# A change to a kernel

A Trainium2 kernel in raw Bass. Each change is traced through the code before it is run; then its result is given, and at the end why.

## The inputs

From the reference program:

~~~python
kernel_name = 'mk_recurrent_d1_jaxref_r4_8e75fa'
~~~

The reference program's inputs, by name, type and shape:

~~~text
L0_attn_x: float32 [8, 1024, 256]
L0_attn_Wq: float32 [256, 256]
L0_attn_Wk: float32 [256, 256]
L0_attn_Wv: float32 [256, 256]
L0_attn_Wo: float32 [256, 256]
L0_attn_rel_emb: float32 [32, 16]
L0_ffn_router_weight: float32 [8, 256]
L0_ffn_gate_up_proj: float32 [8, 512, 256]
L0_ffn_down_proj: float32 [8, 256, 256]
~~~

## The kernel

This version passes the check below. Parts that the changes do not touch are left out, as marked.

~~~python
from contextlib import ExitStack
import concourse.bass as bass
from concourse import mybir
F32 = mybir.dt.float32
BF16 = mybir.dt.bfloat16
I32 = mybir.dt.int32
U32 = mybir.dt.uint32
ALU = mybir.AluOpType
ACT = mybir.ActivationFunctionType
AX = mybir.AxisListType
P = 128
B, S, D = 8, 1024, 256
H, HD = 16, 16
G = 4
NG = H // G
T = S // P
NT = B * T
KD = D // P
E, F = 8, 256
NU = B * NG
EPS = 1e-5
BIG = 1.0e30
LOWEST = -3.0e38
NBUCKET = 32
NREL = 2 * P + P
QCAP = B * S
NX = 2 * B * S // P + E
DUMMY = E * QCAP
NROW = DUMMY + E * P
QTERM = (0, 0, 0, 1, 1, 2)
KTERM = (0, 1, 2, 0, 1, 0)
NTERM = len(QTERM)
KROWS = NTERM * HD
MROWS = 3
def ahead(nc, ctx, prefix, shapes):
    tensors = {name: ctx.enter_context(nc.sbuf_tensor(prefix + name, shape, F32))
               for name, shape in shapes.items()}
    return {"loaded": ctx.enter_context(nc.semaphore(prefix + "loaded")), **tensors}
def phase_a(nc, x, cst, ffn, att, xs, xT_dram, slots_dram, dl_dram, fvec_dram, frow_dram, tab, unused):
    with ExitStack() as ctx:
        def sb(name, shape, dt=F32):
            return ctx.enter_context(nc.sbuf_tensor("a_" + name, shape, dt))
        def sem(name):
            return ctx.enter_context(nc.semaphore("a_" + name))
        ps = ctx.enter_context(nc.psum_tensor("a_ps", [P, 8, 512], F32))
# ... lines 46 to 121 left out
        CST = 16 * 7
        def pairs(eng, body):
            for j in range(2):
                body(0, j, False)
            with eng.Fori(1, B // 2 - 1) as i:
                for j in range(2):
                    body(i, j, False)
            for j in range(2):
                body(B // 2 - 1, j, j == 1)
# ... lines 131 to 137 left out
            def load(blk, j):
                sp.dma_start(xb[:, j], x[bass.ds(blk * S, S), :].rearrange("(t p) d -> p t d", p=P)
                             ).then_inc(x_loaded[j], 16)
            def store(blk, j):
                sp.wait_ge(xT_ready, blk * 4 + 4)
                sp.dma_start(xT_dram[bass.ds(blk, 1)].rearrange("o p k s -> (o p) k s"),
                             xT[:, j]).then_inc(xT_stored[j], 16)
                sp.wait_ge(slot_ready, blk + 1)
                sp.dma_start(slots_dram[bass.ds(blk, 1)].rearrange("o p s -> (o p) s"),
                             slot[:, j]).then_inc(slot_stored[j], 16)
                sp.dma_start(dl_dram[bass.ds(blk, 1)].rearrange("o p s -> (o p) s"),
                             dl[:, j]).then_inc(slot_stored[j], 16)
# ... lines 150 to 156 left out
            def for_later(blk):
                sp.dma_start(ffn["wgu"][:, bass.ds(blk, 1)], cst["wgu"][:, bass.ds(blk, 1)]).then_inc(ffn["loaded"], 16)
                sp.dma_start(ffn["wd"][:, bass.ds(blk, 1)], cst["wd"][:, bass.ds(blk, 1)]).then_inc(ffn["loaded"], 16)
                share = 2 * H // B
                sp.dma_start(frow_dram[bass.ds(blk * share, share)],
                             fvec_dram[bass.ds(blk * share, share), :].unsqueeze(1).to_broadcast([share, P, NREL])
                             ).then_inc(f_stored, 16)
# ... lines 164 to 186 left out
            def scatter(blk, j):
                pool.wait_ge(xn_ready, blk * T + T)
                pool.wait_ge(slot_ready, blk + 1)
                pool.sem_inc(ppassed, 1)
                for c in range(2):
                    for t in range(T):
                        nc.gpsimd.indirect_dma_start(
                            xs[:, :], bass.IndirectOffsetOnAxis(ap=slot[:, j, c * T + t:c * T + t + 1], axis=0),
                            xn[:, j, t, :], None).then_inc(scattered[j], 16)
# ... lines 196 to 208 left out
        def _(act):
            def root(blk):
                act.wait_ge(var_ready, blk + 1)
                nc.scalar.activation(sd[:], var[:], ACT.Sqrt).then_inc(sd_ready, 1)
            root(0)
            def block_(i, j, last):
                blk = i * 2 + j
                if not isinstance(i, int) or i:
                    act.wait_ge(xT_stored[j], i * 16)
                for c in range(4):
                    act.wait_ge(xnT_psum, blk * 4 + c + 1)
                    nc.scalar.copy(xT[:, j, :, c * 256:(c + 1) * 256],
                                   ps[:, c % 2, :].rearrange("p (k s) -> p k s", k=KD)
                                   ).then_inc(xT_ready, 1)
                    if c == 2 and not last:
                        root(blk + 1)
            pairs(act, block_)
        @block.vector
        def _(v):
            n = [0]
            V = nc.vector
            def seq(ins):
                ins.then_inc(dve, 1)
                n[0] += 1
                v.wait_ge(dve, base[0] + n[0])
                return ins
# ... lines 235 to 351 left out
        def _(pe):
            M = nc.tensor
# ... lines 354 to 392 left out
def phase_b(nc, cst, ffn, att, frow_dram, xs, ys, tab):
    U = 4
    with ExitStack() as ctx:
        def sb(name, shape, dt=F32):
            return ctx.enter_context(nc.sbuf_tensor("b_" + name, shape, dt))
        def sem(name):
            return ctx.enter_context(nc.semaphore("b_" + name))
        ps = ctx.enter_context(nc.psum_tensor("b_ps", [P, 8, 512], F32))
# ... lines 401 to 421 left out
        def fixed(t):
            return isinstance(t, int)
        def loop(eng, body):
            for j in range(U):
                body(0, j)
            with eng.Fori(1, NX // U - 1) as i:
                for j in range(U):
                    body(i, j)
            for j in range(U):
                body(NX // U - 1, j)
# ... lines 432 to 434 left out
            def body(i, j):
                t = i * U + j
                if not fixed(t) or t >= U:
                    sp.wait_ge(xT_psum, t - U + 1)
                row = nc.sync.value_load(tab[0:1, 0, bass.ds(t, 1)], min_val=0, max_val=NROW - P)
                sp.dma_start(xt[:, j, :], xs[bass.ds(row, P), :]).then_inc(x_loaded[j], 16)
# ... lines 441 to 456 left out
        def _(pool):
            def body(i, j):
                t = i * U + j
                pool.wait_ge(y_ready, t + 1)
                pool.dma_start(ys[bass.ds(t * P, P), :], y[:, j % 2, :]).then_inc(y_stored[j % 2], 16)
            loop(pool, body)
            for n in range(2):
                pool.wait_ge(y_stored[n], 16 * (NX // 2))
        @block.tensor
        def _(pe):
            M = nc.tensor
            pe.wait_ge(ffn["loaded"], 16 * 2 * E)
            def transpose_x(i, jj):
                t, j = i * U + jj, jj % U
                pe.wait_ge(x_loaded[j], (i + jj // U) * 16 + 16)
                if not fixed(t) or t >= 2:
                    pe.wait_ge(xT_ready, t - 1)
                for k in range(KD):
                    ins = M.transpose(xt_ps[:, j % 2, k * P:(k + 1) * P], xt[:, j, k * P:(k + 1) * P], ident[:])
                ins.then_inc(xT_psum, 1)
            def gate_up(t, j, e):
                pe.wait_ge(xT_ready, t + 1)
                if not fixed(t) or t >= 2:
                    pe.wait_ge(h_ready, t - 1)
                for k in range(KD):
                    ins = M.matmul(gu_ps[:, j % 2, :], xT[:, j % 2, k, :],
                                   wgu[:, bass.ds(e, 1), k, :].rearrange("p o n -> p (o n)"),
                                   start=(k == 0), stop=(k == KD - 1))
                ins.then_inc(gu_psum, 1)
            def transpose_h(t, j):
                pe.wait_ge(h_ready, t + 1)
                if not fixed(t) or t >= 2:
                    pe.wait_ge(hT_ready, t - 1)
                for k in range(KD):
                    ins = M.transpose(ht_ps[:, j % 2, k * P:(k + 1) * P], h[:, j % 2, k * P:(k + 1) * P], ident[:])
                ins.then_inc(hT_psum, 1)
            def down(t, j, e):
                pe.wait_ge(hT_ready, t + 1)
                if not fixed(t) or t >= 2:
                    pe.wait_ge(y_ready, t - 1)
                for k in range(KD):
                    ins = M.matmul(y_ps[:, j % 2, 0:D], hT[:, j % 2, k, :],
                                   wd[:, bass.ds(e, 1), k, :].rearrange("p o n -> p (o n)"),
                                   start=(k == 0), stop=(k == KD - 1))
                ins.then_inc(y_psum, 1)
            def expert(t):
                return nc.tensor.value_load(tab[0:1, 1, bass.ds(t, 1)], min_val=0, max_val=E - 1)
            def body(i, j):
                t = i * U + j
                if not fixed(t) or t < NX - 1:
                    transpose_x(i, j + 1)
                gate_up(t, j, expert(t))
                if not fixed(t) or t >= 1:
                    transpose_h(t - 1, (j - 1) % U)
                if not fixed(t) or t >= 2:
                    down(t - 2, (j - 2) % U, expert(t - 2))
# ... lines 513 to 518 left out
        def _(act):
            def copy_x(t, j):
                act.wait_ge(xT_psum, t + 1)
                if not fixed(t) or t >= 2:
                    act.wait_ge(gu_psum, t - 1)
                nc.scalar.copy(xT[:, j % 2].rearrange("p k s -> p (k s)"),
                               xt_ps[:, j % 2, 0:D]).then_inc(xT_ready, 1)
            def tanh(t, j):
                act.wait_ge(gu_psum, t + 1)
                if not fixed(t) or t >= 2:
                    act.wait_ge(ga_ready, t - 1)
                nc.scalar.activation(th[:, j % 2, :], gu_ps[:, j % 2, 0:F], ACT.Tanh,
                                     scale=0.5).then_inc(th_ready, 1)
            def copy_h(t, j):
                act.wait_ge(hT_psum, t + 1)
                if not fixed(t) or t >= 2:
                    act.wait_ge(y_psum, t - 1)
                nc.scalar.copy(hT[:, j % 2].rearrange("p k s -> p (k s)"),
                               ht_ps[:, j % 2, 0:F]).then_inc(hT_ready, 1)
            def body(i, j):
                t = i * U + j
                if not fixed(t) or t < NX - 1:
                    copy_x(t + 1, (j + 1) % U)
                tanh(t, j)
                if not fixed(t) or t >= 1:
                    copy_h(t - 1, (j - 1) % U)
# ... lines 545 to 548 left out
        def _(v):
            V = nc.vector
            def swiglu(t, j):
                v.wait_ge(th_ready, t + 1)
                V.scalar_tensor_tensor(out=ga[:, j % 2, :], in0=th[:, j % 2, :], scalar=1.0,
                                       in1=gu_ps[:, j % 2, 0:F], op0=ALU.add, op1=ALU.mult).then_inc(ga_ready, 1)
                v.wait_ge(ga_ready, t + 1)
                if not fixed(t) or t >= 2:
                    v.wait_ge(hT_psum, t - 1)
                V.tensor_tensor(h[:, j % 2, :], gu_ps[:, j % 2, F:2 * F], ga[:, j % 2, :],
                                ALU.mult).then_inc(h_ready, 1)
            def copy_y(i, jj):
                t, j = i * U + jj, jj % U
                v.wait_ge(y_psum, t + 1)
                if not fixed(t) or t >= 2:
                    v.wait_ge(y_stored[j % 2], (i * (U // 2) + jj // 2) * 16)
                V.tensor_copy(y[:, j % 2, :], y_ps[:, j % 2, 0:D]).then_inc(y_ready, 1)
            def body(i, j):
                t = i * U + j
                swiglu(t, j)
                if not fixed(t) or t >= 2:
                    copy_y(i, j - 2)
# ... lines 571 to 573 left out
def phase_c(nc, att, xT_dram, part_dram, ctx_dram, slots_dram, dl_dram, unused, ys, gate_dram):
    with ExitStack() as ctx:
        def sb(name, shape, dt=F32):
            return ctx.enter_context(nc.sbuf_tensor("c_" + name, shape, dt))
        def sem(name):
            return ctx.enter_context(nc.semaphore("c_" + name))
        ps = ctx.enter_context(nc.psum_tensor("c_ps", [P, 8, 512], F32))
        NS = 3
        st_ps = [ps[:, n, :] for n in range(NS)]
        o_ps = ps[:, 3:5].rearrange("p b n -> p (b n)")
        NR = 3
        ring = [ps[:, 5 + n, :] for n in range(NR)]
        PS = 2 * G
        ident, wqkv, cos, sin = att["ident"], att["wqkv"], att["cos"], att["sin"]
        tables = att["bias"][:].rearrange("p (h c) r -> p h c r", c=2)
        bias, biasT = tables[:, :, 0], tables[:, :, 1]
        xT = sb("xT", [P, KD, S])
        qst = sb("qst", [P, NG, G, S], BF16)
        kst = sb("kst", [P, NG, G, S], BF16)
        vst = sb("vst", [P, NG, T, G, 2 * HD])
        qkf = sb("qkf", [P, T, 2 * G * HD])
        ra = sb("ra", [P, T // 2, 2 * G * HD])
        rb = sb("rb", [P, T // 2, 2 * G * HD])
        qk = qkf
        part = [sb(f"part{n}", [P, S], BF16) for n in range(3)]
        rest = sb("rest", [P, S])
        mp = sb("mp", [P, G * T, 3])
        mx = sb("mx", [P, G * T])
        mpart = [sb(f"mpart{n}", [G * T, P], BF16) for n in range(3)]
        mr = sb("mr", [G * T, P])
        prob = sb("prob", [P, PS, S])
        oT = sb("oT", [P, S])
        rs = sb("rs", [P, T * G])
        cn = sb("cn", [P, 2, T, G * HD])
        TU = NT // NU
        slot = sb("slot", [P, B, 2 * T], U32)
        yf = sb("yf", [P, B, 2 * T])
        yg = sb("yg", [P, B, 2 * T])
        dl = sb("dl", [P, B, T])
        ex = sb("ex", [P, B, T])
        w1 = sb("w1", [P, B, T])
        w2 = sb("w2", [P, B, T])
        yrow = sb("yrow", [P, NU, 2, TU])
        yw = sb("yw", [P, NU, 2, TU])
        row_now = sb("row_now", [P, 2, TU], U32)
        w_now = sb("w_now", [P, 2, TU])
        y = sb("y", [P, 2, TU, D])
        z = sb("z", [P, TU, D])
        kones = sem("kones")
        vones = sem("vones")
        mp_set = sem("mp_set")
        passed = sem("passed")
        x_loaded = sem("x_loaded")
        ring_full = sem("ring_full")
        qkf_ready = sem("qkf_ready")
        v_ready = sem("v_ready")
        rope_step = sem("rope_step")
        qk_ready = sem("qk_ready")
        p0_ready = sem("p0_ready")
        flat_ready = sem("flat_ready")
        rest_ready = sem("rest_ready")
        p1_ready = sem("p1_ready")
        p2_ready = sem("p2_ready")
        part_stored = sem("part_stored")
        stack_loaded = [sem(f"stack_loaded{n}") for n in range(2)]
        max_done = sem("max_done")
        mx_ready = sem("mx_ready")
        mr_ready = sem("mr_ready")
        m_ready = sem("m_ready")
        m_loaded = sem("m_loaded")
        st_full = sem("st_full")
        biased = sem("biased")
        exped = sem("exped")
        pv_done = sem("pv_done")
        oT_ready = sem("oT_ready")
        o_ready = sem("o_ready")
        rs_ready = sem("rs_ready")
        cn_ready = sem("cn_ready")
        cn_stored = [sem(f"cn_stored{n}") for n in range(2)]
        NW = 3 + 2 * H
        tab_loaded = sem("tab_loaded")
        w_step = sem("w_step")
        y_step = sem("y_step")
        yrow_ready = sem("yrow_ready")
        now_ready = sem("now_ready")
        y_loaded = sem("y_loaded")
        z_step = sem("z_step")
        z_ready = sem("z_ready")
        th_ready = sem("th_ready")
        g_ready = sem("g_ready")
        g_stored = sem("g_stored")
        NSTACK = 6
        def max_items():
            out = []
            for qt in range(T):
                last = (qt + 1) * P
                near = min(last, 512)
                per = 512 // near
                for h0 in range(0, G, per):
                    out.append(("near", qt, h0, per, last - near, near))
                far = last - near
                if far:
                    per = 512 // far if far <= 256 else 1
                    for h0 in range(0, G, per):
                        out.append(("far", qt, h0, per, 0, far))
            return out
        MAXI = max_items()
        NMAX = len(MAXI)
        PROJ = [("proj", p) for p in range(T // 2)]
        QKT = [("qkT", c) for c in range(2)]
        PIECES = [(kt, h, c, min(S - kt * P, c + 512))
                  for kt in range(T) for h in range(G) for c in range(0, S - kt * P, 512)]
        NP = len(PIECES)
        UPTO = [sum(1 for p in PIECES if p[0] <= kt) for kt in range(T)]
        assert NP % NS == 0
        PV = [(kt, max(kt * P, c), c + 512) for kt in range(T) for c in (0, 512) if kt * P < c + 512]
        NPV = len(PV)
        PV_UPTO = [sum(1 for p in PV if p[0] <= kt) for kt in range(T)]
        OWN = []
        for kt in range(T):
            for h in range(G):
                OWN += [("piece", q, p) for q, p in enumerate(PIECES) if p[:2] == (kt, h)]
                if kt and h in (1, 2):
                    OWN += [("pv", *p) for p in [p for p in PV if p[0] == kt - 1][h - 1:h]]
        MAX_AT = (0, 0, 0, 0, 0, 2, 3, 3, 5, 7, 9, 10, 12, 13, 14, 15, 19, 19, 21, 23, 24, 24, 27, 29,
                  31, 32, 32, 34, 37, 38, 39, 39, 44, 44, 46, 48, 50, 51)
        QKT_AT = (9, 13)
        PROJ_AT = (19, 29, 44, 50)
        MT_AT = 55
        P1_AT = 18
        END_AT = (2, 5, 6)
        GATE_AT = 50
        START = -3
        assert len(MAX_AT) == NMAX
        def plan(u):
            fixed = isinstance(u, int)
            todo = []
            if not fixed or -1 <= u < NU - 1:
                todo += [*zip(MAX_AT, MAXI), (MT_AT, ("mT",))]
            if not fixed or -2 <= u < NU - 2:
                todo += [*zip(QKT_AT, QKT)]
            if not fixed or u < NU - 3:
                todo += [*zip(PROJ_AT, PROJ)]
            if fixed and u < 0:
                late = [("ring", it) for _, it in todo if it not in QKT + PROJ]
                early = [("ring", it) for _, it in todo if it in QKT + PROJ]
                split = [("p1", c) for c in range(2)] if u > START else []
                return early + split + late
            out = []
            for n in range(len(OWN) + 1):
                here = [("ring", it) for at, it in todo if at == n]
                if n == 0 and (not fixed or u >= 1):
                    ring_here = len(here)
                    for at, step in reversed([*zip(END_AT, ("last", "back", "norm"))]):
                        here.insert(min(at, ring_here), (step,))
                out += here
                if n == P1_AT and any(it in QKT for _, it in todo):
                    out += [("p1", 0), ("p1", 1)]
                out += [("step", *st) for st in OWN[n:n + 1]]
            return [st[1:] if st[0] == "step" else st for st in out]
        plans = {u: plan(u) for u in [*range(START, 1), 1, NU - 3, NU - 2, NU - 1]}
        def plan_of(u):
            return plans[u if isinstance(u, int) and u in plans else 1]
        def ring_of(u):
            return [st[1] for st in plan_of(u) if st[0] == "ring"]
        NI = len(ring_of(1))
        assert NI % NR == 0 and all(len(ring_of(u)) == NI for u in (-1, 0, 1))
        NFILL = sum(len(ring_of(u)) for u in range(START, -1))
        def ring_no(u, r):
            if isinstance(u, int) and u < -1:
                return sum(len(ring_of(w)) for w in range(START, u)) + r
            short = NI - len(ring_of(NU - 3)) if isinstance(u, int) and u == NU - 2 else 0
            return u * NI + (NI + NFILL - short + r)
        def bank_no(u, r):
            return ring_no(u if isinstance(u, int) else 1, r) % NR
        def run(eng, body):
            for u in range(START, NG):
                body(u, u // NG, u % NG)
            with eng.Fori(1, B - 1) as i:
                for j in range(NG):
                    body(i * NG + j, i, j)
            for j in range(NG):
                body(NU - NG + j, B - 1, j)
        def steps(u):
            r = 0
            for st in plan_of(u):
                if st[0] == "ring":
                    st = (*st, r)
                    r += 1
                yield st
        def later(u, n):
            return not isinstance(u, int) or u >= n
        block = ctx.enter_context(nc.Block())
        @block.sync
        def _(sp):
            def load_x(b):
                if later(b, 1):
                    sp.wait_ge(v_ready, b * NG * (T // 2))
                sp.dma_start(xT[:], xT_dram[bass.ds(b, 1)].rearrange("o p k s -> (o p) k s")
                             ).then_inc(x_loaded, 16)
            def load_stacks(u, j):
                for n, ready in enumerate((p0_ready, p1_ready, p2_ready)):
                    sp.wait_ge(ready, u * 2 + 2)
                    sp.dma_start(part_dram[n], part[n][:]).then_inc(part_stored, 16)
                sp.wait_ge(part_stored, u * 48 + 48)
                half = G * HD * S
                for stack, terms, at in ((qst, QTERM, 0), (kst, KTERM, half)):
                    t = 0
                    while t < NTERM:
                        step = terms[t + 1] - terms[t] if t + 1 < NTERM else 0
                        n = 1
                        while step >= 0 and t + n < NTERM and terms[t + n] - terms[t + n - 1] == step:
                            n += 1
                        src = bass.AP(tensor=part_dram.tensor, offset=terms[t] * 2 * half + at,
                                      ap=[[step * 2 * half, n], [G * S, HD], [1, G * S]])
                        sp.dma_start(stack[t * HD:(t + n) * HD, j % NG].rearrange("p h s -> p (h s)"),
                                     src).then_inc(stack_loaded[j % 2], 16)
                        t += n
            def load_m(u, j):
                sp.wait_ge(m_ready, u * 3 + 3)
                for n in range(3):
                    sp.dma_start(qst[KROWS + n:KROWS + n + 1, j % NG, :, :].rearrange("o h (q i) -> o (h q) i", i=P),
                                 mpart[n][:]).then_inc(m_loaded, 16)
            def store(u, j, b):
                sp.wait_ge(cn_ready, u + 1)
                sp.dma_start(ctx_dram[bass.ds(b * S, S), j * G * HD:(j + 1) * G * HD]
                             .rearrange("(t p) d -> p t d", p=P), cn[:, j % 2]).then_inc(cn_stored[j % 2], 16)
            load_x(0)
            sp.dma_start(slot[:], slots_dram.rearrange("b p s -> p b s")).then_inc(tab_loaded, 16)
            sp.dma_start(dl[:], dl_dram.rearrange("b p s -> p b s")).then_inc(tab_loaded, 16)
            def body(u, i, j):
                items = ring_of(u)
                if later(u, 1):
                    store(u - 1, (j - 1) % NG, i if j else i - 1)
                if QKT[0] in items:
                    if later(u, -1):
                        sp.wait_ge(stack_loaded[(j + 1) % 2], (i * 2 + (j + 1) // 2 + 1) * 16 * NSTACK)
                    load_stacks(u + 2, (j + 2) % NG)
                if later(u, 0):
                    store_gate(u)
                if MAXI[0] in items:
                    load_m(u + 1, (j + 1) % NG)
                if j == 0 and not (isinstance(i, int) and i == B - 1):
                    load_x(i + 1)
            def store_gate(u):
                sp.wait_ge(g_ready, u + 1)
                sp.dma_start(gate_dram[bass.ds(u * TU * P, TU * P), :].rearrange("(t p) d -> p t d", p=P),
                             z[:]).then_inc(g_stored, 16)
            run(sp, body)
            sp.wait_ge(g_stored, 16 * NU)
            store(NU - 1, NG - 1, B - 1)
            for n in range(2):
                sp.wait_ge(cn_stored[n], 16 * (NU // 2))
        @block.tensor
        def _(pe):
            M = nc.tensor
            def take(u, r):
                k = 0
                if r >= NR:
                    it = ring_of(u)[r - NR]
                elif isinstance(u, int) and u == START:
                    return
                else:
                    prev = ring_of(u - 1) if isinstance(u, int) else ring_of(1)
                    it, k = prev[len(prev) - NR + r], -1
                if it[0] == "proj":
                    pe.wait_ge(v_ready, (u + (3 + k)) * (T // 2) + (it[1] + 1))
                elif it[0] == "qkT":
                    pe.wait_ge(flat_ready, (u + (2 + k)) * 2 + (it[1] + 1))
                elif it[0] == "mT":
                    pe.wait_ge(mr_ready, (u + (1 + k)) + 1)
                else:
                    pe.wait_ge(max_done, (u + (1 + k)) * NMAX + (MAXI.index(it) + 1))
            def proj(i, j, p, bank):
                if p == 0 and j % NG == 0:
                    pe.wait_ge(x_loaded, (i + j // NG) * 16 + 16)
                for t in range(2):
                    for k in range(KD):
                        ins = M.matmul(bank[:, t * 256:t * 256 + 3 * G * HD],
                                       xT[:, k, (2 * p + t) * P:(2 * p + t + 1) * P],
                                       wqkv[:, k, j % NG, :], start=(k == 0), stop=(k == KD - 1))
                ins.then_inc(ring_full, 1)
            def qkT(u, c, bank):
                pe.wait_ge(qk_ready, u * 2 + c + 1)
                for t in range(4):
                    ins = M.transpose(bank[:, t * P:(t + 1) * P], qk[:, 4 * c + t, :], ident[:])
                ins.then_inc(ring_full, 1)
            def maxi(u, i, j, it, bank):
                if it == MAXI[0]:
                    pe.wait_ge(stack_loaded[j % 2], (i * 2 + (j // 2 + 1)) * (16 * NSTACK))
                kind, qt, h0, per, k0, keys = it
                for h in range(h0, h0 + per):
                    c = (h - h0) * keys
                    ins = M.matmul(bank[:, c:c + keys], qst[0:KROWS, j % NG, h, qt * P:(qt + 1) * P],
                                   kst[0:KROWS, j % NG, h, k0:k0 + keys], start=True, stop=True)
                ins.then_inc(ring_full, 1)
            def mT(u, bank):
                pe.wait_ge(mx_ready, u + 1)
                M.transpose(bank[0:G * T, 0:P], mx[:], ident[:]).then_inc(ring_full, 1)
            def piece(u, j, q, kt, h, c, e):
                if isinstance(u, int) and u == 0 and q == 0:
                    pe.wait_ge(kones, 1)
                    pe.wait_ge(vones, 2)
                if q == 0:
                    pe.wait_ge(m_loaded, u * 48 + 48)
                if later(u, 1) or q >= NS:
                    pe.wait_ge(exped, u * NP + q - NS + 1)
                M.matmul(st_ps[q % NS][:, 0:e - c], kst[0:KROWS + MROWS, j, h, kt * P:(kt + 1) * P],
                         qst[0:KROWS + MROWS, j, h, kt * P + c:kt * P + e],
                         start=True, stop=True).then_inc(st_full, 1)
            def pv(u, g, kt, c0, c1):
                pe.wait_ge(exped, u * NP + UPTO[kt])
                if kt == 0 and c0 == 0 and later(u, 1):
                    pe.wait_ge(cn_ready, u)
                for h in range(G):
                    ins = M.matmul(o_ps[32 * h:32 * h + 32, c0:c1], vst[:, g, kt, h, :],
                                   prob[:, (kt * G + h) % PS, c0 - kt * P:c1 - kt * P],
                                   start=(kt == 0), stop=(kt == (3 if c1 == 512 else T - 1)))
                ins.then_inc(pv_done, 1)
            def back(u):
                pe.wait_ge(oT_ready, u + 1)
                for t in range(T):
                    ins = M.transpose(o_ps[:, t * P:(t + 1) * P], oT[:, t * P:(t + 1) * P], ident[:])
                ins.then_inc(o_ready, 1)
            def body(u, i, j):
                for st in steps(u):
                    if st[0] == "piece":
                        piece(u, j, st[1], *st[2])
                    elif st[0] == "pv":
                        pv(u, j, *st[1:])
                    elif st[0] == "last":
                        pv(u - 1, (j - 1) % NG, *PV[-1])
                    elif st[0] == "back":
                        back(u - 1)
                    elif st[0] == "ring":
                        it, r = st[1:]
                        bank = ring[bank_no(u, r)]
                        take(u, r)
                        if it[0] == "proj":
                            proj(i, j + 3, it[1], bank)
                        elif it[0] == "qkT":
                            qkT(u + 2, it[1], bank)
                        elif it[0] == "mT":
                            mT(u + 1, bank)
                        else:
                            maxi(u + 1, i, j + 1, it, bank)
            pe.wait_ge(att["loaded"], 16 * NW)
            run(pe, body)
            pv(NU - 1, NG - 1, *PV[-1])
            back(NU - 1)
        @block.vector
        def _(v):
            V = nc.vector
            V.memset(mp[:], LOWEST).then_inc(mp_set, 1)
            v.wait_ge(mp_set, 1)
            V.memset(kst[KROWS:KROWS + MROWS].rearrange("p a h s -> p (a h s)"), 1.0).then_inc(kones, 1)
            v.wait_ge(tab_loaded, 32)
            V.tensor_copy(yf[:], slot[:]).then_inc(y_step, 1)
            v.wait_ge(y_step, 1)
            for e in range(1, E):
                V.tensor_scalar(yg[:], slot[:], float(e * QCAP), None, ALU.is_ge).then_inc(y_step, 1)
                v.wait_ge(y_step, 2 * e)
                V.scalar_tensor_tensor(out=yf[:], in0=yg[:], scalar=unused[:, e - 1:e], in1=yf[:],
                                       op0=ALU.mult, op1=ALU.subtract, reverse1=True).then_inc(y_step, 1)
                v.wait_ge(y_step, 2 * e + 1)
            for c in range(2):
                V.tensor_copy(yrow[:, :, c, :].rearrange("p (b j) t -> p b j t", b=B),
                              yf[:, :, c * T:(c + 1) * T].rearrange("p b (j t) -> p b j t", t=TU)
                              ).then_inc(yrow_ready, 1)
            v.wait_ge(w_step, 1)
            V.tensor_scalar(w2[:], ex[:], 1.0, None, ALU.add).then_inc(w_step, 1)
            v.wait_ge(w_step, 2)
            V.reciprocal(w2[:], w2[:]).then_inc(w_step, 1)
            v.wait_ge(w_step, 3)
            V.tensor_scalar(w1[:], w2[:], 0.5, None, ALU.mult).then_inc(w_step, 1)
            v.wait_ge(w_step, 4)
            V.tensor_tensor(w2[:], w1[:], ex[:], ALU.mult).then_inc(w_step, 1)
            v.wait_ge(w_step, 5)
            for c, w in enumerate((w1, w2)):
                V.tensor_copy(yw[:, :, c, :].rearrange("p (b j) t -> p b j t", b=B),
                              w[:].rearrange("p b (j t) -> p b j t", t=TU)).then_inc(yrow_ready, 1)
            v.wait_ge(att["loaded"], 16 * NW)
            def maxi(u, j, it, bank):
                kind, qt, h0, per, k0, keys = it
                bank = bank[:, 0:per * keys].rearrange("p (h k) -> p h k", h=per)
                out = mp[:].rearrange("p (h q) n -> p h q n", h=G)[:, h0:h0 + per, qt, :]
                if kind == "near":
                    wn = min(2 * P, keys)
                    if keys > wn:
                        V.tensor_reduce(out[:, :, 1], bank[:, :, 0:keys - wn], AX.X, ALU.max)
                    else:
                        v.sem_inc(passed, 1)
                    for h in range(per):
                        ins = V.tensor_tensor_reduce(
                            out=bank[:, h, keys - wn:keys], in0=bank[:, h, keys - wn:keys],
                            in1=biasT[:, (j % NG) * G + h0 + h, 2 * P - wn:2 * P],
                            scale=1.0, scalar=LOWEST, op0=ALU.add, op1=ALU.max,
                            accum_out=out[:, h, 0:1])
                else:
                    ins = V.tensor_reduce(out[:, :, 2], bank, AX.X, ALU.max)
                ins.then_inc(max_done, 1)
                if it == MAXI[-1]:
                    v.wait_ge(max_done, u * NMAX + NMAX)
                    V.tensor_reduce(mx[:], mp[:], AX.X, ALU.max).then_inc(mx_ready, 1)
            def mT(u, bank):
                if later(u, 1):
                    v.wait_ge(m_loaded, u * 48)
                src = bank[0:G * T, 0:P]
                V.tensor_scalar(mpart[0][:], src, -1.0, None, ALU.mult).then_inc(m_ready, 1)
                v.wait_ge(m_ready, u * 3 + 1)
                V.scalar_tensor_tensor(out=mr[:], in0=src, scalar=-1.0, in1=mpart[0][:], op0=ALU.mult,
                                       op1=ALU.subtract).then_inc(mr_ready, 1)
                v.wait_ge(mr_ready, u + 1)
                V.tensor_copy(mpart[1][:], mr[:]).then_inc(m_ready, 1)
                v.wait_ge(m_ready, u * 3 + 2)
                V.tensor_tensor(mpart[2][:], mr[:], mpart[1][:], ALU.subtract).then_inc(m_ready, 1)
            def add_bias(u, j, q, kt, h):
                v.wait_ge(st_full, u * NP + q + 1)
                w = min(2 * P, S - kt * P)
                V.tensor_tensor(st_ps[q % NS][:, 0:w], st_ps[q % NS][:, 0:w],
                                bias[:, j * G + h, 0:w], ALU.add).then_inc(biased, 1)
            def norm(u, i, jj):
                j = jj % NG
                v.wait_ge(o_ready, u + 1)
                heads = o_ps.rearrange("p (h z) -> p h z", z=2 * HD)
                V.reciprocal(rs[:], heads[:, :, HD]).then_inc(rs_ready, 1)
                v.wait_ge(rs_ready, u + 1)
                if later(u, 2):
                    v.wait_ge(cn_stored[j % 2], (i * 2 + jj // 2) * 16)
                V.tensor_tensor(cn[:, j % 2].rearrange("p t (h z) -> p (t h) z", z=HD), heads[:, :, 0:HD],
                                rs[:].unsqueeze(2).to_broadcast([P, T * G, HD]), ALU.mult).then_inc(cn_ready, 1)
            def body(u, i, j):
                for st in steps(u):
                    if st[0] == "piece" and st[2][2] == 0:
                        add_bias(u, j, st[1], *st[2][:2])
                    elif st[0] == "norm":
                        norm(u - 1, i, j - 1)
                    elif st[0] == "ring" and st[1][0] not in ("proj", "qkT"):
                        it, r = st[1:]
                        v.wait_ge(ring_full, ring_no(u, r) + 1)
                        if it[0] == "mT":
                            mT(u + 1, ring[bank_no(u, r)])
                        else:
                            maxi(u + 1, j + 1, it, ring[bank_no(u, r)])
            run(v, body)
            norm(NU - 1, B - 1, NG - 1)
        @block.scalar
        def _(act):
            def proj(u, j, p, bank):
                src = bank.rearrange("p (t c) -> p t c", t=2)
                w = 2 * G * HD
                at = slice(2 * p, 2 * p + 2)
                nc.scalar.copy(qkf[:, at, :], src[:, :, 0:w]).then_inc(qkf_ready, 1)
                nc.scalar.copy(vst[:, j % NG, at, :, 0:HD],
                               src[:, :, w:w + G * HD].rearrange("p t (h z) -> p t h z", z=HD)).then_inc(v_ready, 1)
            def qkT(u, c, bank):
                at = slice(c * 512, (c + 1) * 512)
                if later(u, 1) and c == 0:
                    act.wait_ge(part_stored, u * 48)
                nc.scalar.copy(part[0][:, at], bank).then_inc(p0_ready, 1)
                nc.scalar.copy(rest[:, at], bank).then_inc(flat_ready, 1)
            def second(u, c):
                act.wait_ge(rest_ready, u * 2 + c + 1)
                nc.scalar.copy(part[1][:, c * 512:(c + 1) * 512],
                               rest[:, c * 512:(c + 1) * 512]).then_inc(p1_ready, 1)
            def piece(u, q, kt, h, c, e):
                if h == 0 and c == 0 and (later(u, 1) or kt >= 2):
                    act.wait_ge(pv_done, u * NPV + (PV_UPTO[kt - 2] if kt >= 2 else kt - 1))
                if c == 0:
                    act.wait_ge(biased, u * (T * G) + (kt * G + h + 1))
                else:
                    act.wait_ge(st_full, u * NP + q + 1)
                nc.scalar.activation(prob[:, (kt * G + h) % PS, c:e], st_ps[q % NS][:, 0:e - c],
                                     ACT.Exp).then_inc(exped, 1)
            def tanh(u):
                act.wait_ge(z_ready, u + 1)
                nc.scalar.activation(y[:, 0], z[:], ACT.Tanh, scale=0.5).then_inc(th_ready, 1)
            def copy_o(u):
                act.wait_ge(pv_done, u * NPV + NPV)
                nc.scalar.copy(oT[:], o_ps).then_inc(oT_ready, 1)
            def body(u, i, j):
                for n, st in enumerate(steps(u)):
                    if n == GATE_AT and later(u, 0):
                        tanh(u)
                    if st[0] == "piece":
                        piece(u, st[1], *st[2])
                    elif st[0] == "last":
                        copy_o(u - 1)
                    elif st[0] == "p1":
                        second(u + 2, st[1])
                    elif st[0] == "ring" and st[1][0] in ("proj", "qkT"):
                        it, r = st[1:]
                        act.wait_ge(ring_full, ring_no(u, r) + 1)
                        if it[0] == "proj":
                            proj(u + 3, j + 3, it[1], ring[bank_no(u, r)])
                        else:
                            qkT(u + 2, it[1], ring[bank_no(u, r)])
            act.wait_ge(tab_loaded, 32)
            nc.scalar.activation(ex[:], dl[:], ACT.Exp).then_inc(w_step, 1)
            run(act, body)
            copy_o(NU - 1)
        @block.gpsimd
        def _(pool):
            nc.gpsimd.memset(vst[:, :, :, :, HD + 1:2 * HD], 0.0).then_inc(vones, 1)
            nc.gpsimd.memset(vst[:, :, :, :, HD:HD + 1], 1.0).then_inc(vones, 1)
            pool.wait_ge(att["loaded"], 16 * NW)
            def rope(u):
                wh = G * HD // 2
                def halves(a):
                    return a.rearrange("p t (a z) -> p t a z", a=2)
                for c in range(2):
                    at = slice(4 * c, 4 * c + 4)
                    pool.wait_ge(qkf_ready, u * 4 + (2 * c + 2))
                    if later(u, 1) or c:
                        pool.wait_ge(qk_ready, u * 2 + c)
                    nc.gpsimd.tensor_tensor(ra[:], qkf[:, at, :], cos[:, at, :], ALU.mult).then_inc(rope_step, 1)
                    for o in range(2):
                        to, of = slice(o * wh, (o + 1) * wh), slice((1 - o) * wh, (2 - o) * wh)
                        nc.gpsimd.tensor_tensor(halves(rb[:])[:, :, :, to], halves(qkf[:, at, :])[:, :, :, of],
                                                halves(sin[:, at, :])[:, :, :, to], ALU.mult).then_inc(rope_step, 1)
                    pool.wait_ge(rope_step, u * 6 + (3 * c + 3))
                    nc.gpsimd.tensor_tensor(qk[:, at, :], ra[:], rb[:], ALU.add).then_inc(qk_ready, 1)
            def split(u):
                for c in range(2):
                    at = slice(c * 512, (c + 1) * 512)
                    pool.wait_ge(flat_ready, u * 2 + (c + 1))
                    nc.gpsimd.tensor_tensor(rest[:, at], rest[:, at], part[0][:, at],
                                            ALU.subtract).then_inc(rest_ready, 1)
                for c in range(2):
                    at = slice(c * 512, (c + 1) * 512)
                    pool.wait_ge(p1_ready, u * 2 + (c + 1))
                    nc.gpsimd.tensor_tensor(part[2][:, at], rest[:, at], part[1][:, at],
                                            ALU.subtract).then_inc(p2_ready, 1)
            def gather(u):
                if later(u, 1):
                    pool.wait_ge(g_ready, u)
                nc.gpsimd.tensor_copy(row_now[:], yrow[:, bass.ds(u, 1)].rearrange("p o c t -> p (o c) t")
                                      ).then_inc(now_ready, 1)
                nc.gpsimd.tensor_copy(w_now[:], yw[:, bass.ds(u, 1)].rearrange("p o c t -> p (o c) t")
                                      ).then_inc(now_ready, 1)
                pool.wait_ge(now_ready, u * 2 + 2)
                pool.sem_inc(passed, 1)
                for c in range(2):
                    for t in range(TU):
                        nc.gpsimd.indirect_dma_start(
                            y[:, c, t, :], None, ys[:, :],
                            bass.IndirectOffsetOnAxis(ap=row_now[:, c, t:t + 1], axis=0)
                        ).then_inc(y_loaded, 16)
            def gate(u, half):
                if half == 0:
                    pool.wait_ge(y_loaded, u * (16 * 2 * TU) + 16 * 2 * TU)
                    nc.gpsimd.tensor_tensor(y[:].rearrange("p c t d -> p (c t) d"), y[:].rearrange("p c t d -> p (c t) d"),
                                            w_now[:].rearrange("p c t -> p (c t)").unsqueeze(2)
                                            .to_broadcast([P, 2 * TU, D]), ALU.mult).then_inc(z_step, 1)
                    pool.wait_ge(z_step, u * 2 + 1)
                    if later(u, 1):
                        pool.wait_ge(g_stored, u * 16)
                    nc.gpsimd.tensor_tensor(z[:], y[:, 0], y[:, 1], ALU.add).then_inc(z_ready, 1)
                else:
                    pool.wait_ge(th_ready, u + 1)
                    nc.gpsimd.tensor_tensor(y[:, 1], y[:, 0], z[:], ALU.mult).then_inc(z_step, 1)
                    pool.wait_ge(z_step, u * 2 + 2)
                    nc.gpsimd.tensor_tensor(z[:], z[:], y[:, 1], ALU.add).then_inc(g_ready, 1)
            def body(u):
                gather(u)
                if not (isinstance(u, int) and u + 2 >= NU):
                    split(u + 2)
                gate(u, 0)
                gate(u, 1)
                if not (isinstance(u, int) and u + 3 >= NU):
                    rope(u + 3)
            rope(0)
            for u in range(2):
                split(u)
                rope(u + 1)
            pool.wait_ge(yrow_ready, 4)
            body(0)
            with pool.Fori(1, NU - 3) as u:
                body(u)
            for u in range(NU - 3, NU):
                body(u)
def phase_d(nc, x, cst, ident, ctx_dram, gate_dram, out):
    with ExitStack() as ctx:
        def sb(name, shape, dt=F32):
            return ctx.enter_context(nc.sbuf_tensor("d_" + name, shape, dt))
        def sem(name):
            return ctx.enter_context(nc.semaphore("d_" + name))
        ps = ctx.enter_context(nc.psum_tensor("d_ps", [P, 4, 512], F32))
        wo = sb("wo", [P, KD, D])
        cx = sb("cx", [P, 2, T, D])
        xr = sb("xr", [P, 2, T, D])
        g2 = sb("g2", [P, 2, T, D])
        cT = sb("cT", [P, 2, D])
        fd = sb("fd", [P, 2, D])
        ob = sb("ob", [P, 2, T, D])
        cst_loaded = sem("cst_loaded")
        c_loaded = [sem(f"c_loaded{n}") for n in range(2)]
        cT_psum = sem("cT_psum")
        cT_ready = sem("cT_ready")
        s_psum = sem("s_psum")
        fd_ready = sem("fd_ready")
        o_ready = sem("o_ready")
        o_stored = [sem(f"o_stored{n}") for n in range(2)]
        block = ctx.enter_context(nc.Block())
        def later(i, n):
            return not isinstance(i, int) or i >= n
        def tiles(eng, body):
            for j in range(2):
                for t in range(T):
                    body(0, j, t)
            with eng.Fori(1, B // 2 - 1) as i:
                for j in range(2):
                    for t in range(T):
                        body(i, j, t)
            for j in range(2):
                for t in range(T):
                    body(B // 2 - 1, j, t)
# ... lines 1191 to 1193 left out
            def load(b, j):
                rows = bass.ds(b * S, S)
                for dst, src in ((cx, ctx_dram), (g2, gate_dram), (xr, x)):
                    sp.dma_start(dst[:, j], src[rows, :].rearrange("(t p) d -> p t d", p=P)).then_inc(c_loaded[j], 16)
            def store(b, j):
                sp.wait_ge(o_ready, b * T + T)
                sp.dma_start(out[bass.ds(b * S, S), :].rearrange("(t p) d -> p t d", p=P),
                             ob[:, j]).then_inc(o_stored[j], 16)
# ... lines 1202 to 1212 left out
        def _(pe):
            M = nc.tensor
            pe.wait_ge(cst_loaded, 16)
            def transpose(i, j, t):
                n = (i * 2 + j) * T + t
                if t == 0:
                    pe.wait_ge(c_loaded[j % 2], i * 48 + (48 if j < 2 else 96))
                if later(i, 1) or j or t >= 2:
                    pe.wait_ge(cT_ready, n - 1)
                for k in range(KD):
                    ins = M.transpose(ps[:, t % 2, k * P:(k + 1) * P], cx[:, j % 2, t, k * P:(k + 1) * P], ident[:])
                ins.then_inc(cT_psum, 1)
            def project(i, j, t):
                n = (i * 2 + j) * T + t
                pe.wait_ge(cT_ready, n + 1)
                if later(i, 1) or j or t >= 2:
                    pe.wait_ge(fd_ready, n - 1)
                for k in range(KD):
                    ins = M.matmul(ps[:, 2 + t % 2, 0:D], cT[:, t % 2, k * P:(k + 1) * P], wo[:, k, :],
                                   start=(k == 0), stop=(k == KD - 1))
                ins.then_inc(s_psum, 1)
            def body(i, j, t):
                if not (isinstance(i, int) and i == B // 2 - 1 and j == 1 and t == T - 1):
                    transpose(i, *((j, t + 1) if t < T - 1 else (j + 1, 0)))
                project(i, j, t)
# ... lines 1238 to 1240 left out
        def _(act):
            def body(i, j, t):
                n = (i * 2 + j) * T + t
                act.wait_ge(cT_psum, n + 1)
                if later(i, 1) or j or t >= 2:
                    act.wait_ge(s_psum, n - 1)
                nc.scalar.copy(cT[:, t % 2, :], ps[:, t % 2, 0:D]).then_inc(cT_ready, 1)
            tiles(act, body)
        @block.vector
        def _(v):
            V = nc.vector
            def body(i, j, t):
                n = (i * 2 + j) * T + t
                if t == 0:
                    v.wait_ge(c_loaded[j], i * 48 + 48)
                v.wait_ge(s_psum, n + 1)
                if later(i, 1) or j or t >= 2:
                    v.wait_ge(o_ready, n - 1)
                V.tensor_tensor(fd[:, t % 2, :], ps[:, 2 + t % 2, 0:D], g2[:, j, t, :],
                                ALU.mult).then_inc(fd_ready, 1)
                v.wait_ge(fd_ready, n + 1)
                if t == 0 and later(i, 1):
                    v.wait_ge(o_stored[j], i * 16)
                V.scalar_tensor_tensor(out=ob[:, j, t, :], in0=fd[:, t % 2, :], scalar=0.5,
                                       in1=xr[:, j, t, :], op0=ALU.mult, op1=ALU.add).then_inc(o_ready, 1)
            tiles(v, body)
def build(nc, x, cst, out):
    xs = nc.dram_tensor("queue_x", [NROW, D], F32, kind="Internal").ap()
    ys = nc.dram_tensor("tiles_y", [NX * P, D], F32, kind="Internal").ap()
    xT_dram = nc.dram_tensor("xT", [B, P, KD, S], F32, kind="Internal").ap()
    slots_dram = nc.dram_tensor("slots", [B, P, 2 * T], U32, kind="Internal").ap()
    dl_dram = nc.dram_tensor("logit_diff", [B, P, T], F32, kind="Internal").ap()
    fvec_dram = nc.dram_tensor("bias_by_distance", [2 * H, NREL], F32, kind="Internal").ap()
    frow_dram = nc.dram_tensor("bias_rows", [2 * H, P, NREL], F32, kind="Internal").ap()
    part_dram = nc.dram_tensor("parts", [3, P, S], BF16, kind="Internal").ap()
    gate_dram = nc.dram_tensor("gate", [B * S, D], F32, kind="Internal").ap()
    ctx_dram = nc.dram_tensor("context", [B * S, D], F32, kind="Internal").ap()
    with ExitStack() as ctx:
        tab = ctx.enter_context(nc.sbuf_tensor("tile_table", [1, 2, NX], I32))
        unused = ctx.enter_context(nc.sbuf_tensor("unused", [P, E], F32))
# ... lines 1281 to 1304 left out
    def rope_table(t):
        q = np.repeat(t * scale, G, axis=1)
        k = np.repeat(t, G, axis=1)
        return np.ascontiguousarray(np.concatenate([q, k], 1).reshape(T, P, 2 * G * HD).transpose(1, 0, 2)).astype(f32)
# ... lines 1309 to 1331 left out
def kernel(L0_attn_x, L0_attn_Wq, L0_attn_Wk, L0_attn_Wv, L0_attn_Wo, L0_attn_rel_emb,
# ... lines 1333 to 1336 left out
    def rows(w):
        return np.ascontiguousarray(np.asarray(w).reshape(KD, P, -1).transpose(1, 0, 2))
# ... lines 1339 to 1355 left out
    aps = {n: nc.dram_tensor("in_" + n, a.shape, mybir.dt.from_np(a.dtype), kind="ExternalInput").ap()
           for n, a in data.items()}
    out = nc.dram_tensor("out", [B * S, D], F32, kind="ExternalOutput").ap()
# ... lines 1359 to 1362 left out
~~~

## The check

Each version is built for the chip and then run in the instruction-level simulator with its race detector on. The run must end, and the outputs must be finite and agree with the reference within bounds. A version can fail by a data race, a semaphore race, a deadlock, NaN or inf, wrong values, a read of memory that it has not written, or a refusal by the build. The simulator fills memory that was never written with NaN and refuses most reads of bytes that still belong to an earlier tile. The race detector takes semaphore waits and drains, with what follows from them, as order. Queue order serves between TensorE's matmuls and transposes, except in the row-tile case below; on another engine it does not order a compute instruction's write after an earlier compute instruction's read, whatever the distance. It also counts as data races, when nothing orders them, two engines on one PSUM bank and 32-partition quadrant, reads included; two matmuls from different row tiles of one tiling mode into one bank and quadrant; and two Pool instructions in which different Q7 cores both read or both write the same 16 partitions, the cores being counted from each operand's start partition. A wait on an engine's compute instruction covers its earlier compute instructions. Most reads of SBUF or PSUM bytes last written under another tensor's name are refused, padding included.

## Change 1, to the kernel above

~~~diff
--- before.py
+++ after.py
@@ -701,8 +701,8 @@
         PROJ_AT = (19, 29, 44, 50)
         MT_AT = 55
         P1_AT = 18
+        GATE_AT = 36
         END_AT = (2, 5, 6)
-        GATE_AT = 50
         START = -3
         assert len(MAX_AT) == NMAX
         def plan(u):
@@ -729,6 +729,8 @@
                 out += here
                 if n == P1_AT and any(it in QKT for _, it in todo):
                     out += [("p1", 0), ("p1", 1)]
+                if n == GATE_AT:
+                    out.append(("gate",))
                 out += [("step", *st) for st in OWN[n:n + 1]]
             return [st[1:] if st[0] == "step" else st for st in out]
         plans = {u: plan(u) for u in [*range(START, 1), 1, NU - 3, NU - 2, NU - 1]}
@@ -809,12 +811,12 @@
                     if later(u, -1):
                         sp.wait_ge(stack_loaded[(j + 1) % 2], (i * 2 + (j + 1) // 2 + 1) * 16 * NSTACK)
                     load_stacks(u + 2, (j + 2) % NG)
-                if later(u, 0):
-                    store_gate(u)
                 if MAXI[0] in items:
                     load_m(u + 1, (j + 1) % NG)
                 if j == 0 and not (isinstance(i, int) and i == B - 1):
                     load_x(i + 1)
+                if later(u, 0):
+                    store_gate(u)
             def store_gate(u):
                 sp.wait_ge(g_ready, u + 1)
                 sp.dma_start(gate_dram[bass.ds(u * TU * P, TU * P), :].rearrange("(t p) d -> p t d", p=P),
@@ -1052,11 +1054,11 @@
                 act.wait_ge(pv_done, u * NPV + NPV)
                 nc.scalar.copy(oT[:], o_ps).then_inc(oT_ready, 1)
             def body(u, i, j):
-                for n, st in enumerate(steps(u)):
-                    if n == GATE_AT and later(u, 0):
-                        tanh(u)
+                for st in steps(u):
                     if st[0] == "piece":
                         piece(u, st[1], *st[2])
+                    elif st[0] == "gate":
+                        tanh(u)
                     elif st[0] == "last":
                         copy_o(u - 1)
                     elif st[0] == "p1":
~~~

### Trace

1. Hunks, in order.
 - Constants: `GATE_AT` goes from 50 to 36; no buffer is touched.
 - `plan`: a `("gate",)` entry is appended when `n == GATE_AT`, an index into `OWN`, so the step lists read by PE, DVE, ACT and SP gain an item.
 - `body` on sync: `store_gate(u)` moves behind `load_m` and `load_x`; this touches `g_ready`, `g_stored`, `z`, `m_loaded` and `xT`.
 - `body` on scalar: `enumerate` goes, and `tanh(u)` is issued at the gate step; this touches `z`, `y[:, 0]`, `z_ready` and `th_ready`.

2. Is index 36 reached once per unit? Pieces: kt 0..3 give 2 per head, kt 4..7 give 1, so NP = 32 + 16 = 48. PV has 8 + 4 = 12 entries. `OWN` takes two for each of kt-1 = 0..3 and one for each of 4..6, that is 11. Its length is 59, so `range(60)` passes 36 exactly once. For u = -3..-1 `return early + split + late` leaves first, which matches the old `later(u, 0)`. Loop trips and u = 2, 3 use `plans[1]`, which has the gate; NU-3 to NU-1 have their own.

3. Does the new tuple disturb other readers? `st[1:] if st[0] == "step" else st` keeps `("gate",)`. `ring_of` keeps only "ring", so NI stays 38 + 1 + 2 + 4 = 45 and bank numbers are unchanged. In `steps`, r advances on ring only. PE's chain has no arm for "gate". DVE tests `st[0] == "piece"` before indexing `st[2][2]`. SP uses only `ring_of`. Nothing indexes past the one-element tuple.

4. Can ACT block at the gate for work that it issues later? `act.wait_ge(z_ready, u + 1)` needs Pool's `gate(u, 0)`, which follows `gather(u)` and `split(u + 2)`. The split needs `flat_ready` from `qkT` at 9 and 13, and `p1_ready` from `second` at P1_AT 18. All precede 36 on ACT. For u = NU-2 and NU-1 Pool skips the split. Pool's `rope(u + 3)` needs projections at 44 and 50, behind the gate, but it also follows `gate(u, 1)` on Pool. The earlier `rope(u + 2)` uses projections of body u-1. No cycle on this side.

5. Does the sync move close one? `gate(u, 0)` waits `g_stored, u * 16`, thus `store_gate(u - 1)`, now behind `load_m(u)` and perhaps `load_x`. `load_m(u)` waits `m_ready, u * 3 + 3`, made by DVE's `mT(u)` at 55 of body u-1. That needs ACT past `tanh(u - 1)` only. `load_x(i + 1)` at u-1 = 4i waits v_ready 16(i+1); unit 4i+3 is projected at 19..50 of that same body. Both finish without body u.
 First trip: u = 0 has no `g_stored` wait; `load_m(1)` needs m_ready 6, and `load_x(1)` needs v_ready 16, from units 0..3, then `store_gate(0)` needs g_ready 1. Middle, u = 5: store 4 is behind `load_m(5)` and `load_x(2)`, both met from body 4. Last, u = 31: no `load_m`, no `load_x`; `store_gate(31)`, then g_stored 512. The induction holds.

6. Does `load_m` or `load_x` lose an order that the g_ready wait used to supply? `load_m(u+1)` writes qst rows 96..98 in slot (u+1)%4, last read by pieces of u-3; m_ready leads back through `ring_full` to PE's mT, behind those pieces, in TensorE order. `mpart` is rewritten only after `v.wait_ge(m_loaded, u * 48)`. `load_x` overwrites xT after v_ready, which follows `ring_full` of every projection of the batch. Neither used the gate chain.

7. Do y and z stay ordered? Pool writes z after g_stored; ACT reads it after z_ready and writes y[:, 0]. Pool reads both after th_ready, rewrites z, and SP stores after g_ready. `gather(u+1)` overwrites y only after `pool.wait_ge(g_ready, u)` for its own u, so the half-one reads are over. g_stored has one DMA in flight, since the next z needs the previous count.

8. Did moving the z_ready and th_ready waits remove cover for something else on ACT? `proj` overwriting qkf is covered by ACT's `ring_full` wait for both `qkT` items at 9 and 13, whose transposes waited on `qk_ready`. Rewriting `rest` and the parts is covered by `part_stored`, which follows SP's p2_ready wait. On Pool, rope has its own `qkf_ready` and `qk_ready` waits, and split has flat and p1. None depends on the tanh position.

9. Left-out parts hold no line of phase_c touched here. No space or operand changes. The riskiest item is ACT stalling at the earlier gate while the store sits behind `load_m`; `P1_AT = 18` before 36, with mT(u) at 55 of the preceding body, closes it. No fault was found, so the forecast is a clean run.

Verdict before the run: it passes the check (chance of passing: 95 in 100).

### Result

The version passed the check.

## Why change 1 passed

A near version deadlocked:

~~~text
DeadlockException: Deadlock detected!
simulate(): machine quiescent with 62 timeline(s) still parked — deadlock:
  core 0 I-10747: parked on SemWait { wait: SyncWait { sync_type: semaphore, id: 190, ant_name: Some("c_z_ready"), wait_mode: sem_ge_imm, wait_value: Some(1), wait_reg: None }, receive_overhead_ns: 8 }
  core 0 I-12884: parked on SemWait { wait: SyncWait { sync_type: semaphore, id: 163, ant_name: Some("c_p1_ready"), wait_mode: sem_ge_imm, wait_value: Some(5), wait_reg: None }, receive_overhead_ns: 35 }
[cut]
~~~

From that version to this one:

~~~diff
--- before.py
+++ after.py
@@ -702,6 +702,6 @@
         MT_AT = 55
         P1_AT = 18
+        GATE_AT = 36
         END_AT = (2, 5, 6)
-        GATE_AT = 35
         START = -3
         assert len(MAX_AT) == NMAX
@@ -730,4 +730,6 @@
                 if n == P1_AT and any(it in QKT for _, it in todo):
                     out += [("p1", 0), ("p1", 1)]
+                if n == GATE_AT:
+                    out.append(("gate",))
                 out += [("step", *st) for st in OWN[n:n + 1]]
             return [st[1:] if st[0] == "step" else st for st in out]
@@ -1053,9 +1055,9 @@
                 nc.scalar.copy(oT[:], o_ps).then_inc(oT_ready, 1)
             def body(u, i, j):
-                for n, st in enumerate(steps(u)):
-                    if n == GATE_AT and later(u, 0):
-                        tanh(u)
+                for st in steps(u):
                     if st[0] == "piece":
                         piece(u, st[1], *st[2])
+                    elif st[0] == "gate":
+                        tanh(u)
                     elif st[0] == "last":
                         copy_o(u - 1)
~~~

The weak spot is where ACT waits in `tanh`. Before `z_ready`, Pool runs `gather(u)`, then `split(u + 2)`, whose second loop waits on `p1_ready`. ACT raises that in `second`, so `("p1", 0)` and `("p1", 1)` must come before the gate on ACT's queue.

In the passing version the gate is counted in `OWN` entries: `if n == GATE_AT` with 36, after `if n == P1_AT` with 18. That order holds whatever ring items are inserted.

The near version counted every step through `enumerate`. For u = 0, before p1, there are 18 `OWN` entries, 16 `MAX_AT` items and 2 `QKT` items, so p1 sits at indices 36 and 37. `GATE_AT = 35` put `tanh(0)` ahead of it.

The message fits by value: `c_z_ready` at 1 is `tanh(0)`; `c_p1_ready` at 5 is `split(2)` with c = 0, since 2 * 2 + 1 = 5. ACT waits for Pool and Pool for ACT. The message does not draw the cycle; the values single out these two waits. The ordering rule comes from the code.

The old 50 was also behind p1. By the same count, 36 kept under `enumerate` would still stop before `("p1", 0)` (not run).

On a chip. No chip run of this version is shown, and a pass in the simulator leaves that open.

The trace in hindsight. Step 4 decided it: the split needs `second` "at P1_AT 18", ahead of 36, both counted in `OWN`.

Step 9 is false in "ACT stalling at the earlier gate". The old 50 counted all steps. For u = 0 the new gate has 36 `OWN` entries, 28 `MAX_AT`, 2 `QKT`, 2 `PROJ` and 2 p1 steps before it: index 70. With the three end steps of a middle unit it is 73. Only the last unit is earlier: 36 + 3 = 39.

The result settles the doubt of step 5 about `store_gate` behind `load_m` and `load_x`: no deadlock occurred.

To carry over. When a blocking step is placed by index, check what the index counts, and locate it by hand against the step on the same queue that the awaited engine itself needs.
